# A change to a kernel

A Trainium2 kernel in raw Bass. Each change is traced through the code before it is run; then its result is given, and at the end why.

## The inputs

From the reference program:

~~~python
kernel_name = 'mk_adj_ffn_d1_adj_r2_f2d2fd'
~~~

The reference program's inputs, by name, type and shape:

~~~text
x: float32 [10000, 128]
adj: float32 [10000, 10000]
L0_gnn_item_feat: float32 [10000, 128]
L0_gnn_W_item: float32 [128, 128]
L0_gnn_b_item: float32 [128]
L0_gnn_W_user: float32 [128, 128]
L0_gnn_b_user: float32 [128]
L0_ffn_W_ih: float32 [512, 128]
L0_ffn_W_hh: float32 [512, 128]
L0_ffn_b_ih: float32 [512]
L0_ffn_b_hh: float32 [512]
L0_ffn_W_lin: float32 [2, 128]
L0_ffn_b_lin: float32 [2]
L0_ffn_fw_att: float32 [1, 128]
L0_ffn_bw_att: float32 [1, 128]
~~~

## The kernel

This version passes the check below. Parts that the changes do not touch are left out, as marked.

~~~python
from contextlib import ExitStack
import concourse.bass as bass
from concourse import mybir
P = 128
N = 10000
HID = 128
NB = 20
BW = N // NB
CH = N // P
TAIL = N - CH * P
STACK = (0, 32, 64)
STACKED = STACK[-1] + TAIL
PIECES = 20
# ... lines 14 to 16 left out
RAW = 4
CUT = 4
HALF = 2
HALVES = 2 * PIECES
LAST = PIECES - 1
assert PIECES % RAW == 0 and HALVES % CUT == 0 and SIZES[LAST] < MAXC == 2 * HALF
SUB = 4
SW = BW // SUB
HB = BW // 2
# ... lines 26 to 29 left out
K = 250
L = N // K
W = L
STEPS = W + L
KG = K // 2
HL = L // 2
PAIRS = L // 2
SLOTS = K + 1
XC = 256
ROW = XC + 2
WHOLE = BW // L
assert BW - WHOLE * L == HL
OUTS = 25
OW = N // OUTS
# ... lines 44 to 49 stand in the diff
T_BANK = (4, 5)
D_BANK = (6, 7)
# ... lines 52 to 61 stand in the diff
    f32 = mybir.dt.float32
    f32r = mybir.dt.float32r
    i32 = mybir.dt.int32
    ALU = mybir.AluOpType
    ACT = mybir.ActivationFunctionType
    ds = bass.ds
    x1_dram = nc.dram_tensor("x1_copy", (P, N), f32).ap()
    ctx = ExitStack()
    with ctx:
# ... lines 71 to 76 left out
        u = sb("u", [P, L * SLOTS])
        centre = sb("centre", [P, P])
        ident = sb("ident", [P, P])
# ... lines 80 to 85 left out
        bu = sb("bu", [P, 1])
        wx = sb("wx", [P, 4 * HID])
        wx_hi = sb("wx_hi", [P, 4 * HID], f32r)
        wx_lo = sb("wx_lo", [P, 4 * HID], f32r)
        wh = sb("wh", [P, 4 * HID])
# ... lines 91 to 103 left out
        wd = sb("wd", [P, HID])
# ... lines 105 to 113 left out
        xb = sb("xb", [P, 2, BW], f32, first)
        v = sb("v", [P, BW], f32, first)
        normed = sb("normed", [P, SUB * HID], f32, first)
# ... lines 117 to 119 left out
        rl = un_bb[:, 0:BW]
        moments = sb("moments", [SW, SUB, 6], f32, first)
# ... lines 122 to 126 left out
        rstd = sb("rstd", [SW, SUB], f32, first)
        shift_rows = sb("shift_rows", [SW, SUB], f32, first)
# ... lines 129 to 131 left out
        psG = pb("psG", [P, 2, 512], first)
        psT = pb("psT", [P, SUB * HID], first)
        psV = pb("psV", [P, 512], first)
# ... lines 135 to 137 left out
        u_hi = sb("u_hi", [P, L * ROW], f32r)
        u_lo = sb("u_lo", [P, L * ROW], f32r)
        hist = sb("hist", [P, L, K])
        C = sb("C", [P, K])
        go = sb("go", [P, 2, 2 * KG])
# ... lines 143 to 168 left out
        psZ = pb("psZ", [P, 8, 512])
# ... lines 170 to 183 left out
        halves_done = sem("halves_done")
# ... lines 185 to 187 left out
        prep = sem("prep")
# ... lines 189 to 198 left out
        ln_moments = sem("ln_moments")
# ... lines 200 to 203 left out
        ln_scale = sem("ln_scale")
        ln_normed = sem("ln_normed")
        ln_back = sem("ln_back")
        u_ready = sem("u_ready")
        x1_back = sem("x1_back")
        end_relu = sem("end_relu")
        end_x1 = sem("end_x1")
        end_rows = sem("end_rows")
        end_normed_a = sem("end_normed_a")
        end_normed_v = sem("end_normed_v")
        end_back = [sem("end_back0"), sem("end_back1")]
        end_u01 = sem("end_u01")
        end_u_a = sem("end_u_a")
        end_u_v = sem("end_u_v")
        special = sem("special")
        pads = sem("pads")
        hi2_ready = sem("hi2_ready")
        lo2_ready = sem("lo2_ready")
        z0_ready = [sem("z0_a"), sem("z0_b")]
        z1_ready = [sem("z1_a"), sem("z1_b")]
        t0_ready = [sem("t0_a"), sem("t0_b")]
        t1_ready = [sem("t1_a"), sem("t1_b")]
        parts = [sem("parts_a"), sem("parts_b")]
        c_ready = [sem("c_a"), sem("c_b")]
        th_ready = [sem("th_a"), sem("th_b")]
# ... lines 229 to 274 left out
        def steps_view():
            return u[:, :].rearrange("p (l s) -> p s l", s=SLOTS)
# ... lines 277 to 291 left out
        def zb(g, bank, par):
            return psZ[:, 2 * par + bank, :].rearrange("p (q s) -> p q s", s=XC)[:, :, g * KG:(g + 1) * KG]
# ... lines 294 to 297 left out
        def tb(g, j, n=1):
            return psZ[:, T_BANK[g], j * KG:(j + n) * KG]
        def group(t, g):
            return t[:, g * KG:(g + 1) * KG]
        block = ctx.enter_context(nc.Block())
        @block.sync
        def _(sp):
# ... lines 305 to 308 left out
            def load_block(j, wait=True, move=True, prefetch=True, items={}):
                for r in range(PIECES):
                    for h in range(2):
                        landed = raw_in[2 * (r % RAW) + h]
                        n, at = half_cols(r, h)
# ... lines 314 to 356 left out
        def _(pool):
# ... lines 358 to 375 left out
            for at in STACK:
                pool.tensor_copy(item_tail[:, at:at + TAIL], u[:, L + CH * P:L + N]).then_inc(item_tail_ready, 1)
            with nc.gpsimd.Fori(1, 2 * NB - 1) as m:
                inv_std(m)
            pool.wait_ge(u_ready, 1)
            pool.tensor_copy(by_step(0, HL, 0, 1), by_step(HL, L, 1, 2)).then_inc(special, 1)
            pool.tensor_copy(by_step(HL, L, 0, 1), by_step(0, HL, 2, 3)).then_inc(special, 1)
            inv_std(2 * NB - 1)
            pool.wait_ge(end_u_v, 1)
            pool.tensor_copy(u_head[:, :], by_step(0, L, 1, 2)).then_inc(special, 1)
            pool.memset(run[:, 0, 0, :], 0.0).then_inc(run_ready, 1)
            pool.memset(cum_head[:, 0:1], 0.0).then_inc(head_x, 1)
            pool.wait_ge(special, 3)
# ... lines 389 to 392 left out
            def move_special(a, b, s):
                for t in (u_hi, u_lo):
                    pool.tensor_copy(slot(t, a, a + HL, 1), slot(t, b, b + HL, s)).then_inc(special, 1)
# ... lines 396 to 398 left out
            pool.wait_ge(z1_ready[0], HL + 1)
            move_special(0, HL, 2)
            pool.wait_ge(z1_ready[0], 2 * HL + 1)
# ... lines 402 to 405 left out
            pool.tensor_copy(x1[:, HL:L], x1[:, 2 * L:2 * L + HL]).then_inc(head_x, 1)
            pool.wait_ge(h_ready[0], W)
            pool.wait_ge(h_ready[1], W)
            pool.tensor_copy(cap_h[:, 2:K - 1], hist[:, L - 1, 3:K]).then_inc(cap_h_ready, 1)
# ... lines 410 to 413 left out
            def write_y(i, par):
                rows = y[:, :].rearrange("p (k l) -> p l k", l=L)[:, ds(2 * i, 2), :]
                pool.tensor_tensor(rows, own[:, par, :, :], run_c[:, par, :, :], ALU.add).then_inc(y_ready, 1)
            def sums(i, par, reset=False):
# ... lines 418 to 430 left out
                rows = x1[:, :].rearrange("p (k l) -> p l k", l=L)[:, ds(2 * i, 2), :]
                pool.tensor_tensor(own[:, par, :, :], hist[:, ds(2 * i, 2), :], rows, ALU.add).then_inc(base_ready, 1)
# ... lines 433 to 442 left out
            pool.wait_ge(h_ready[0], W + HL)
            pool.tensor_copy(cap_h[:, 1:2], hist[:, HL - 1, 0:1]).then_inc(cap_h_ready, 1)
            pool.tensor_copy(cap_h[:, 0:1], hist[:, HL - 1, 2:3]).then_inc(cap_h_ready, 1)
# ... lines 446 to 462 left out
        def _(act):
            act.dma_start(wi[:, :], w_itemT).then_inc(wi_in, 16)
            act.dma_start(bi_row[:, :], b_item[0:1, :]).then_inc(bi_in, 16)
            act.dma_start(xb[:, 0, :], xT[:, cols(0)]).then_inc(x_in[0], 16)
            act.dma_start(wu[:, :], w_userT).then_inc(wu_in, 16)
            act.dma_start(bu[:, :], b_user).then_inc(wu_in, 16)
            act.wait_ge(const_ready, 7)
            nc.scalar.activation(normed[0:1, 0:1], ones[0:1, 0:1], ACT.Copy)
            def late_loads(r):
                if r == 0:
                    act.dma_start(wx[:, :], w_ihT).then_inc(wx_in, 16)
# ... lines 474 to 476 left out
                if r == 2:
                    act.dma_start(xb[:, 1, :], xT[:, cols(1)]).then_inc(x_in[1], 16)
                if r == 4:
                    act.dma_start(wh[:, :], w_hhT).then_inc(w_in, 16)
                if r == 6:
                    act.dma_start(wl[:, :], w_linT).then_inc(w_in, 16)
                if r == 7:
                    act.dma_start(bl[:, :], b_lin[0:1, :].to_broadcast([P, 2])).then_inc(w_in, 16)
# ... lines 485 to 488 left out
            def relu(j):
                act.wait_ge(halves_done, HALVES * (j + 1))
                nc.scalar.activation(rl[:, :], psG[:, j % 2, 0:BW], ACT.Relu, bias=bu[:, 0:1])\
                    .then_inc(relu_done, 1)
            def normalise(m):
                act.wait_ge(ln_scale, m + 1)
                for s in range(SUB):
                    last = nc.scalar.activation(normed[0:SW, s * HID:(s + 1) * HID], psT[0:SW, s * HID:(s + 1) * HID],
                                                ACT.Identity, bias=shift_rows[:, s:s + 1], scale=rstd[:, s:s + 1])
                last.then_inc(ln_normed, 1)
            def out_v(m):
                act.wait_ge(ln_back, m + 1)
                nc.scalar.activation(v[:, :], psV[:, 0:BW], ACT.Copy).then_inc(v_ready, 1)
            def out_u(m, odd, pair):
# ... lines 503 to 506 left out
                nc.scalar.activation(steps[:, ds(first + 2 * BW // L * pair, WHOLE), :],
                                     psV[:, a:b].rearrange("p (s l) -> p s l", l=L), ACT.Copy, bias=1.0)
                half, a = (slice(HL, L), 0) if odd else (slice(0, HL), WHOLE * L)
                nc.scalar.activation(steps[:, ds(1 + WHOLE + 2 * BW // L * pair, 1), half],
                                     psV[:, a:a + HL].unsqueeze(1), ACT.Copy, bias=1.0).then_inc(u_ready, 1)
            def split_hi(j, r, h, wait=True):
                s = 2 * r + h
                n, at = half_cols(r, h)
# ... lines 515 to 517 left out
                if wait or s >= CUT:
                    act.wait_ge(halves_done, HALVES * j + (s - CUT + 1))
                nc.scalar.activation(a_hi[:, s % CUT, 0:n], raw[:, r % RAW, at:at + n], ACT.Copy)\
# ... lines 521 to 543 left out
            def item_hi_part(q):
                act.wait_ge(item_sum, q + 1)
                n = min(4, CH + 1 - 4 * q) * HID
                src = u[:, L + 4 * q * P:L + 4 * q * P + n] if q < QUADS - 1 else sq[:, 0:n]
                nc.scalar.activation(item_hi[:, 4 * q * HID:4 * q * HID + n], src, ACT.Copy)\
                    .then_inc(item_hi_ready, 1)
            item_hi_part(0)
            body(0, wait=False, has2=False, items=True)
            with nc.scalar.Fori(0, NB // 2 - 1) as i:
# ... lines 553 to 590 stand in the diff
                if bank == 0:
                    act.wait_ge(z0_ready[g], n + 1)
                    nc.scalar.activation(tb(g, 0, 2).rearrange("p (q k) -> p q k", k=KG), zb(g, 0, par), ACT.Tanh)\
                        .then_inc(t0_ready[g], 1)
                else:
                    act.wait_ge(z1_ready[g], n + 1)
                    nc.scalar.activation(go[:, g, :].rearrange("p (q k) -> p q k", k=KG), zb(g, 1, par), ACT.Tanh)\
                        .then_inc(t1_ready[g], 1)
            def cell_tanh(n, g):
                act.wait_ge(c_ready[g], n + 1)
                nc.scalar.activation(tb(g, 3), group(C, g), ACT.Tanh, scale=0.5).then_inc(th_ready[g], 1)
            def scale_gated(i, par):
# ... lines 603 to 605 left out
                nc.scalar.activation(mgh[:, par, :, :], gh[:, par, :, :], ACT.Copy, scale=mbw[:, 0:1])\
                    .then_inc(mgh_ready, 1)
            def scale_run(i, par):
# ... lines 609 to 611 left out
                nc.scalar.activation(run_c[:, par, :, :], run[:, par, :, :], ACT.Copy, scale=dfb[:, 0:1])\
                    .then_inc(run_c_ready, 1)
            def lstm(n, par, extra=None):
                gate_pair(n, 0, 0, par)
                gate_pair(n, 0, 1, par)
                gate_pair(n, 1, 0, par)
                cell_tanh(n, 0)
                gate_pair(n, 1, 1, par)
                if extra is not None:
                    extra()
                cell_tanh(n, 1)
# ... lines 623 to 632 stand in the diff
                    lstm(4 * i + r, r % 2, lambda: input_hi(4 * i + r + 1))
            for n in range(W // 2 - 4, W // 2):
                lstm(n, n % 2, lambda: input_hi((n + 1) % PAIRS))
            with nc.scalar.Fori(W // 8, W // 4) as i:
                for r in range(4):
                    lstm(4 * i + r, r % 2)
            for r in range(3):
                lstm(W + r, r % 2)
            lstm_pair(0, 0)
# ... lines 642 to 648 left out
            nc.scalar.activation(shift[:, :], cum[:, 0:K], ACT.Identity, scale=dfb[:, 0:1], bias=total[:, 0:1])\
# ... lines 650 to 652 left out
            with act.If(redo > 0):
                act.wait_ge(out_done, 16 * OUTS)
                act.dma_start(x1, x1_dram).then_inc(g_x1, 16)
                with nc.scalar.Fori(0, N) as t:
                    act.wait_ge(g_z, t + 1)
                    nc.scalar.activation(g_gt[:, :], psZ[:, 0, 0:4], ACT.Tanh).then_inc(g_t, 1)
                    act.wait_ge(g_c, t + 1)
                    nc.scalar.activation(g_tanh[:, :], g_C[:, :], ACT.Tanh, scale=0.5).then_inc(g_th, 1)
# ... lines 661 to 665 left out
        def _(pe):
            def to_rows(m, par):
                if not (isinstance(m, int) and m == 0):
                    pe.wait_ge(ln_normed, m)
                for s in range(SUB):
                    last = pe.transpose(psT[0:SW, s * HID:(s + 1) * HID], xb[:, par, s * SW:(s + 1) * SW], ident[:, :])
                last.then_inc(ln_rows, 1)
            def to_columns(m, reader=None, count=0):
                pe.wait_ge(ln_normed, m + 1)
                if reader is not None:
                    pe.wait_ge(reader, count)
                for s in range(SUB):
                    last = pe.transpose(psV[:, s * SW:(s + 1) * SW], normed[0:SW, s * HID:(s + 1) * HID],
                                        ident[0:SW, 0:SW])
                last.then_inc(ln_back, 1)
            def body(j, par, has2=True, has1=True, items=False):
                bank = psG[:, par, 0:BW]
                for r in range(PIECES):
# ... lines 684 to 687 left out
                    for h in range(2):
                        s = 2 * r + h
                        pe.wait_ge(lo_ready, HALVES * j + s + 1)
                        for i in range(half_cols(r, h)[0] // BW):
                            c = STARTS[r] + h * HALF + i
                            if c == CH:
                                last = pe.matmul(bank, item_hi[0:STACKED, c * HID:(c + 1) * HID],
# ... lines 695 to 702 left out
                            last = pe.matmul(bank, w_lo, hi, start=False, stop=False)
                        last.then_inc(halves_done, 1)
# ... lines 705 to 729 left out
                    if has1 and r == AT["back1"]:
                        to_columns(2 * j + 1, u_ready if has2 else v_ready, j if has2 else 1)
            def item_quad(q):
# ... lines 733 to 740 left out
                for c in range(4 * q, min(4 * q + 4, CH + 1)):
                    rows = P if c < CH else STACKED
                    columns = u[:, L + c * P:L + (c + 1) * P] if c < CH else item_tail[:, :]
                    last = pe.matmul(psI[0:rows, q % 2, (c % 4) * HID:(c % 4 + 1) * HID], columns, wi[:, :],
                                     start=True, stop=True)
                last.then_inc(item_psum, 1)
# ... lines 747 to 753 left out
            with nc.tensor.Fori(0, NB // 2 - 1) as i:
                body(2 * i + 1, 1)
                body(2 * i + 2, 0)
            body(NB - 1, 1, has1=False)
            def from_input_f32(n, g, row):
                for bank in range(2):
                    for j in range(2):
                        q = 2 * bank + j
                        if n == 0 and q == 1:
                            continue
                        at = j * XC + g * KG
                        last = pe.matmul(psZ[:, 2 * n + bank, at:at + KG], wx[:, q * HID:(q + 1) * HID],
                                         u[:, row * SLOTS + g * KG:row * SLOTS + (g + 1) * KG],
# ... lines 767 to 796 stand in the diff
                    hi, lo = (t[:, ds(row * ROW + late, XC)] for t in (u_hi, u_lo))
                    z = psZ[:, 2 * par + q // 2, (q % 2) * XC:(q % 2 + 1) * XC]
                    if part == 0:
                        pe.matmul(z, w_hi, hi, start=(q % 2 == 0), stop=False, skip_group_check=True)
                    if part == 1:
                        pe.matmul(z, w_hi, lo, start=False, stop=False, skip_group_check=True)
                    if part == 2:
                        pe.matmul(z, w_lo, hi, start=False, stop=False, skip_group_check=True)
            def from_state(n, g, row, par):
                pe.wait_ge(h_ready[g], n)
                for bank in range(2):
                    if g == 1:
                        pe.wait_ge((t0_ready, t1_ready)[bank][0], n + 1)
                    for j in range(2):
                        q = 2 * bank + j
                        at = j * XC + g * KG
                        last = pe.matmul(psZ[:, 2 * par + bank, at:at + KG], wh[:, q * HID:(q + 1) * HID],
                                         hist[:, row, g * KG:(g + 1) * KG], start=False, stop=True,
                                         skip_group_check=True)
                    last.then_inc((z0_ready, z1_ready)[bank][g], 1)
            def logits(row, par, half):
                pe.matmul(psZ[:, D_BANK[par], half * K:(half + 1) * K], wd[:, :], hist[:, row, :],
                          start=True, stop=True).then_inc(d_ready, 1)
            def lstm(n, row, par, next_row, late=0, lo=None, logit=None):
                from_state(n, 0, row, par)
                if next_row is not None:
                    if lo is not None:
                        pe.wait_ge(lo2_ready, lo)
                    pe.wait_ge(t1_ready[1], n)
                    from_input(PASSES[:BETWEEN], next_row, 1 - par, late)
                from_state(n, 1, row, par)
                if logit is not None:
                    logit()
                if next_row is not None:
                    from_input(PASSES[BETWEEN:], next_row, 1 - par, late)
            def lstm_pair(i, par):
                for half in range(2):
                    n = W + 2 * i + half + 1
                    if half == 0 and not (isinstance(i, int) and i < 2):
# ... lines 836 to 853 stand in the diff
                for r in range(4):
                    lstm(4 * i + r, 4 * i + r - 1, r % 2, 4 * i + r + 1, lo=2 * i + (r + 1) // 2)
            for n in range(W - 4, W - 1):
                lstm(n, n - 1, n % 2, n + 1, lo=(n + 1) // 2)
            pe.wait_ge(special, 5)
            pe.wait_ge(lo2_ready, PAIRS)
            lstm(W - 1, W - 2, 1, 0, 1)
            lstm(W, W - 1, 0, 1, 1)
            pe.wait_ge(wd_ready, 2)
            pe.wait_ge(head_h, 1)
            pe.matmul(psZ[:, D_BANK[1], 0:L], wd[:, :], h_head[:, :], start=True, stop=True).then_inc(head_d, 1)
# ... lines 865 to 870 left out
            pe.wait_ge(special, 7)
# ... lines 872 to 877 left out
            def add_up(w, columns, at, first=False, last=False):
                return pe.matmul(psZ[:, SUM_BANK[at], 0:K], w[:, :], columns, start=first, stop=last,
                                 skip_group_check=True)
            def add_total(columns, first=False, last=False):
                return pe.matmul(psZ[:, TOT_BANK, 0:K], ident[:, :], columns, start=first, stop=last)
            pe.wait_ge(t1_ready[0], STEPS)
            pe.wait_ge(t1_ready[1], STEPS)
            pe.wait_ge(run_ready, 2 * PAIRS - 1)
            add_up(ident, hist[:, L - 2, :], 0, first=True)
# ... lines 887 to 895 left out
            add_up(ident, last_row(x1, L - 2), 0, last=True).then_inc(row_sums, 1)
            pe.wait_ge(gated, PAIRS + 1)
            add_total(gh[:, 1, 1, :], last=True).then_inc(totals, 1)
# ... lines 899 to 901 left out
            add_up(ident, last_row(x1, L - 1), 1, last=True).then_inc(row_sums, 1)
            pe.wait_ge(check, 5)
            pe.matmul(psZ[:, OK_BANK, 0:1], ones[:, :], okmin[:, :], start=True, stop=True).then_inc(ok_sum, 1)
            pe.wait_ge(flag_ready, 1)
            redo = pe.value_load(flag[0:1, 0:1], min_val=0, max_val=1)
            with pe.If(redo > 0):
                pe.wait_ge(g_restored, 2)
                with nc.tensor.Fori(0, K) as k:
                    with nc.tensor.Fori(0, L) as l:
                        pe.wait_ge(g_h, k * L + l + 1)
                        for q in range(4):
# ... lines 913 to 915 left out
                            last = pe.matmul(psZ[:, 0, q:q + 1], wh[:, q * HID:(q + 1) * HID], g_H[:, :],
                                             start=False, stop=True)
                        last.then_inc(g_z, 1)
# ... lines 919 to 924 left out
        def _(dve):
            def stats(m):
                dve.wait_ge(ln_rows, m + 1)
                for s in range(SUB):
                    dve.bn_stats(moments[:, s, :], psT[0:SW, s * HID:(s + 1) * HID]).then_inc(ln_moments, 1)
            def pair_up(m):
                dve.wait_ge(ln_moments, SUB * (m + 1))
                dve.tensor_tensor(mean_gap[:, :], moments[:, :, 1], moments[:, :, 4], ALU.subtract).then_inc(ln_pair, 1)
                dve.tensor_tensor(spread[:, :], moments[:, :, 2], moments[:, :, 5], ALU.add).then_inc(ln_pair, 1)
                dve.tensor_tensor(mean_sum[:, :], moments[:, :, 1], moments[:, :, 4], ALU.add).then_inc(ln_pair, 1)
            def eps(m):
                dve.wait_ge(ln_pair, 3 * (m + 1))
                dve.tensor_tensor(gap_sq[:, :], mean_gap[:, :], mean_gap[:, :], ALU.mult).then_inc(ln_terms, 1)
                dve.tensor_scalar(spread[:, :], spread[:, :], 1.0 / HID, EPS, ALU.mult, ALU.add).then_inc(ln_terms, 1)
                dve.wait_ge(ln_terms, 2 * (m + 1))
                dve.scalar_tensor_tensor(var[:, :], gap_sq[:, :], 0.25, spread[:, :], ALU.mult, ALU.add)\
                    .then_inc(ln_eps, 1)
            def row_scale(m):
                dve.wait_ge(ln_rstd, m + 1)
                dve.scalar_tensor_tensor(shift_rows[:, :], mean_sum[:, :], -0.5, rstd[:, :], ALU.mult, ALU.mult)\
                    .then_inc(ln_scale, 1)
            def add_relu(j):
                dve.wait_ge(relu_done, j + 1)
                dve.tensor_tensor(xb[:, j % 2, :], xb[:, j % 2, :], rl[:, :], ALU.add).then_inc(x1_ready, 1)
            def split_lo(j, r, h):
                s = 2 * r + h
                n, at = half_cols(r, h)
                dve.wait_ge(hi_ready, HALVES * j + s + 1)
                tail = s == HALVES - 1
                m = n - BW if tail else n
                last = dve.tensor_tensor(a_lo[:, s % CUT, 0:m], raw[:, r % RAW, at:at + m],
                                         a_hi[:, s % CUT, 0:m].bitcast(f32), ALU.subtract)
                if tail:
                    mid = slice(STACK[1], STACK[1] + TAIL)
                    last = dve.tensor_tensor(a_hi[mid, s % CUT, m:n], raw[mid, r % RAW, at + m:at + n],
                                             a_hi[mid, s % CUT, m:n].bitcast(f32), ALU.subtract)
                last.then_inc(lo_ready, 1)
            def item_sum_part(q):
# ... lines 963 to 971 left out
                dve.memset(sq[:, 0:n * HID], 0.0).then_inc(prep, 1)
                dve.wait_ge(prep, 1)
                for c0, c1, a, b in ((0, n - 1, 0, P), *((n - 1, n, a, a + TAIL) for a in STACK)):
                    dve.tensor_tensor(sq[a:b, c0 * HID:c1 * HID].rearrange("p (c h) -> p c h", h=HID),
                                      psI[a:b, q % 2, c0 * HID:c1 * HID].rearrange("p (c h) -> p c h", h=HID),
                                      bi[a:b, :].unsqueeze(1).to_broadcast([b - a, c1 - c0, HID]), ALU.add)\
                        .then_inc(item_sum if a == STACK[-1] else prep, 1)
                dve.wait_ge(prep, 4)
            def item_lo_part(q):
# ... lines 981 to 983 left out
                last = dve.tensor_tensor(item_lo[:, 4 * q * HID:(4 * q + n) * HID], src,
                                         item_hi[:, 4 * q * HID:(4 * q + n) * HID].bitcast(f32), ALU.subtract)
                if q == QUADS - 1:
                    low = slice(STACK[-1], STACKED)
                    own_hi = item_hi[low, CH * HID:(CH + 1) * HID]
                    last.then_inc(prep, 1)
                    dve.wait_ge(prep, 5)
                    last = dve.tensor_tensor(own_hi, sq[low, (n - 1) * HID:n * HID], own_hi.bitcast(f32), ALU.subtract)
                last.then_inc(item_ready, 1)
            def prepare(r):
                if r == PREP["wx"]:
                    dve.wait_ge(wx_psum, 1)
                    for q0, q1, by in ((0, 2, 0.5), (2, 3, 1.0), (3, 4, 0.5)):
                        dve.tensor_scalar(wx[:, q0 * HID:q1 * HID], psW[:, q0 * HID:q1 * HID], by, None, ALU.mult)\
                            .then_inc(prep, 1)
                if r == PREP["wh"]:
                    dve.wait_ge(w_in, 16 * 5)
                    for q0, q1, by in ((0, 2, 0.25), (2, 3, 0.5), (3, 4, 0.25)):
                        dve.tensor_scalar(wh[:, q0 * HID:q1 * HID], wh[:, q0 * HID:q1 * HID], by, None, ALU.mult)\
                            .then_inc(prep, 1)
                if r == PREP["small"]:
                    dve.tensor_tensor(wdc[:, :], wl[:, 1:2], wl[:, 0:1], ALU.subtract).then_inc(prep, 1)
                    dve.tensor_tensor(thr0[:, :], bl[:, 0:1], bl[:, 1:2], ALU.subtract).then_inc(prep, 1)
                    dve.tensor_scalar(hfw[:, :], fwc[:, :], 0.5, None, ALU.mult).then_inc(prep, 1)
                    dve.tensor_scalar(mbw[:, :], bwc[:, :], -0.5, None, ALU.mult).then_inc(prep, 1)
                if r == PREP["wx_hi"]:
                    dve.wait_ge(prep, 15)
                    dve.tensor_scalar(wx_hi[:, :], wx[:, :], 1.0, None, ALU.mult).then_inc(prep, 1)
                    dve.tensor_tensor(dfb[:, :], hfw[:, :], mbw[:, :], ALU.add).then_inc(dfb_ready, 1)
                if r == PREP["wx_lo"]:
                    dve.wait_ge(prep, 16)
                    dve.tensor_tensor(wx_lo[:, :], wx[:, :], wx_hi[:, :].bitcast(f32), ALU.subtract).then_inc(prep, 1)
                if r == PREP["wd"]:
                    dve.wait_ge(dfb_ready, 1)
                    dve.tensor_scalar(dfd[:, :], ident[:, :], dfb[:, 0:1], None, ALU.mult).then_inc(dfd_ready, 1)
                    dve.tensor_scalar(thr[:, :], thr0[:, :], 2.0, None, ALU.mult).then_inc(wd_ready, 1)
                    dve.tensor_scalar(wd[:, :], ones[:, :], wdc[:, 0:1], None, ALU.mult).then_inc(wd_ready, 1)
            def body(j, has2=True, has1=True, items=False):
                for r in range(PIECES):
# ... lines 1023 to 1030 left out
                    if items and r == FIRST["stats"]:
                        stats(0)
                        pair_up(0)
                        eps(0)
                    if items and r == FIRST["scale"]:
                        row_scale(0)
# ... lines 1037 to 1040 left out
                    if has2 and r == AT["pair2"]:
                        pair_up(2 * j)
                    if has2 and r == AT["eps2"]:
                        eps(2 * j)
                    if has2 and r == AT["scale2"]:
                        row_scale(2 * j)
                    if has1 and r == AT["stats1"]:
                        stats(2 * j + 1)
                    if has1 and r == AT["pair1"]:
                        pair_up(2 * j + 1)
                    if has1 and r == AT["eps1"]:
                        eps(2 * j + 1)
                    if has1 and r == AT["scale1"]:
                        row_scale(2 * j + 1)
            dve.wait_ge(bi_psum, 1)
            dve.tensor_copy(bi[:, :], psW[:, 0:HID]).then_inc(bi_ready, 1)
            dve.wait_ge(bi_ready, 1)
            item_sum_part(0)
            item_sum_part(1)
            item_lo_part(0)
            body(0, has2=False, items=True)
# ... lines 1062 to 1094 stand in the diff
                    .then_inc(parts[g], 1)
            def input_product(n, g):
                dve.wait_ge(t1_ready[g], n + 1)
                dve.scalar_tensor_tensor(ig[:, g, :], tb(g, 0), 1.0, go[:, g, 0:KG], ALU.add, ALU.mult)\
                    .then_inc(parts[g], 1)
            def cell(n, g):
                dve.wait_ge(parts[g], 2 * n)
                dve.scalar_tensor_tensor(group(C, g), tb(g, 2), 0.5, ig[:, g, :], ALU.mult, ALU.add)\
                    .then_inc(c_ready[g], 1)
            def state(n, g, row):
                dve.wait_ge(th_ready[g], n + 1)
                dve.scalar_tensor_tensor(hist[:, row, g * KG:(g + 1) * KG], go[:, g, KG:2 * KG], 1.0, tb(g, 3),
                                         ALU.add, ALU.mult).then_inc(h_ready[g], 1)
            def lstm(n, row):
                forget_product(n, 0)
                input_product(n, 0)
                cell(n, 0)
                forget_product(n, 1)
                state(n, 0, row)
                input_product(n, 1)
                cell(n, 1)
                state(n, 1, row)
            def gate(i, par):
                dve.wait_ge(d_ready, 2 * i + 2)
                if not (isinstance(i, int) and i < 2):
                    dve.wait_ge(run_ready, 2 * i - 1)
                    dve.wait_ge(mgh_ready, i - 1)
                d = psZ[:, D_BANK[par], 0:2 * K].rearrange("p (s k) -> p s k", k=K)
                dve.scalar_tensor_tensor(gh[:, par, :, :], d, thr[:, 0:1], hist[:, ds(2 * i, 2), :],
                                         ALU.is_gt, ALU.mult).then_inc(gated, 1)
            def lstm_pair(i, par):
# ... lines 1126 to 1141 stand in the diff
                    lstm(4 * i + r, 4 * i + r)
            dve.wait_ge(h_ready[0], W)
            dve.tensor_copy(h_head[:, :], hist[:, :, 1]).then_inc(head_h, 1)
            dve.wait_ge(c_ready[0], W)
            dve.wait_ge(c_ready[1], W)
            dve.tensor_copy(cap_c[:, 2:K - 1], C[:, 3:K]).then_inc(cap_ready, 1)
            dve.wait_ge(wd_ready, 2)
            lstm(W, 0)
            lstm(W + 1, 1)
            dve.wait_ge(head_d, 1)
            dve.scalar_tensor_tensor(gh_head[:, :], psZ[:, D_BANK[1], 0:L], thr[:, 0:1], h_head[:, :],
                                     ALU.is_gt, ALU.mult).then_inc(head_steps, 1)
# ... lines 1154 to 1159 left out
            dve.scalar_tensor_tensor(y_head[:, :], gh_head[:, :], mbw[:, 0:1], h_head[:, :], ALU.mult, ALU.add)\
# ... lines 1161 to 1163 left out
            dve.scalar_tensor_tensor(y_head[:, :], cum_head[:, 0:L], dfb[:, 0:1], y_head[:, :], ALU.mult, ALU.add)\
# ... lines 1165 to 1172 left out
            dve.wait_ge(c_ready[0], W + HL)
            dve.tensor_copy(cap_c[:, 1:2], C[:, 0:1]).then_inc(cap_ready, 1)
            dve.tensor_copy(cap_c[:, 0:1], C[:, 2:3]).then_inc(cap_ready, 1)
# ... lines 1176 to 1181 left out
            def gate_row(half):
                dve.scalar_tensor_tensor(gh[:, 1, half, :], psZ[:, D_BANK[1 - half], 0:K], thr[:, 0:1],
                                         hist[:, L - 2 + half, :], ALU.is_gt, ALU.mult).then_inc(gated, 1)
# ... lines 1185 to 1223 left out
            dve.wait_ge(c_ready[0], STEPS)
            dve.wait_ge(c_ready[1], STEPS)
# ... lines 1226 to 1228 left out
            dve.tensor_tensor(dif[:, 0:K - 1], hist[:, L - 1, 0:K - 1], cap_h[:, :], ALU.subtract).then_inc(check, 1)
            dve.tensor_tensor(dif[:, K - 1:], C[:, 0:K - 1], cap_c[:, :], ALU.subtract).then_inc(check, 1)
            dve.wait_ge(check, 2)
            dve.tensor_tensor(dif[:, :], dif[:, :], dif[:, :], ALU.mult).then_inc(check, 1)
# ... lines 1233 to 1240 left out
            dve.tensor_scalar(y[:, 2 * L:2 * L + HL], y[:, HL:L], shift_ps[:, 0:1], None, ALU.add).then_inc(head_out, 1)
# ... lines 1242 to 1248 left out
            dve.tensor_scalar(flag[:, :], psZ[:, OK_BANK, 0:1], float(P) - 0.5, None, ALU.is_lt).then_inc(flag_ready, 1)
            dve.wait_ge(flag_ready, 1)
            redo = dve.value_load(flag[0:1, 0:1], min_val=0, max_val=1)
            with dve.If(redo > 0):
                dve.wait_ge(out_done, 16 * OUTS)
                head_hi, head_lo = (slot(t, 0, L, 1).rearrange("p l s -> p (l s)") for t in (u_hi, u_lo))
                dve.tensor_scalar(head_hi, u_head[:, :], 1.0, None, ALU.mult).then_inc(g_restored, 1)
# ... lines 1256 to 1277 left out
                with nc.vector.Fori(0, NB) as f:
                    rows = g_hist_rows[:, ds(f * BW, BW)]
# ... lines 1280 to 1294 left out
                    dve.tensor_tensor(x1[:, ds(f * BW, BW)], rows, x1[:, ds(f * BW, BW)], ALU.add).then_inc(g_out, 1)
                dve.wait_ge(g_out, 4 * NB + 1)
# ... lines 1297 to 1299 left out
                with nc.vector.Fori(0, OUTS) as f:
                    rows = y[:, ds(f * OW, OW)]
                    dve.tensor_scalar(rows, rows, total[:, 0:1], None, ALU.add).then_inc(g_final, 1)
# ... lines 1303 to 1331 left out
~~~

## The check

Each version is built for the chip and then run in the instruction-level simulator with its race detector on. The run must end, and the outputs must be finite and agree with the reference within bounds. A version can fail by a data race, a semaphore race, a deadlock, NaN or inf, wrong values, a read of memory that it has not written, or a refusal by the build. The simulator fills memory that was never written with NaN and refuses most reads of bytes that still belong to an earlier tile.

## Change 1, to the kernel above

~~~diff
--- before.py
+++ after.py
@@ -44,6 +44,7 @@
 PASSES = [(q, part) for q in range(4) for part in range(3)]
 HI_ONLY = [(q, part) for part in (0, 2) for q in range(4)]
 LO_ONLY = [(q, 1) for q in range(4)]
+KEEP_WARM = 8
 BETWEEN = 4
 HANDOVER_TOL = 2.0 ** -19
 assert K * L == N and OW % L == 0 and L % 8 == 0 and OW >= 3 * L
@@ -52,10 +53,10 @@
 SUM_BANK, TOT_BANK = (0, 3), 1
 SHIFT_BANK, OK_BANK = 4, 2
 CHECK_AFTER = 15
+PREP = dict(wx=8, wh=10, small=11, wx_hi=12, wx_lo=13, wd=14)
 AT = dict(relu=1, x1=2, bias=2, rows2=3, stats2=4, pair2=5, eps2=5, scale2=6, norm2=7, back2=8, out2=10,
           rows1=12, stats1=13, pair1=14, eps1=14, scale1=15, norm1=16, back1=17, out1=19,
           store=7, load=11, wx=10)
-PREP = dict(wx=8, wh=10, small=11, wx_hi=12, wx_lo=13, wd=14)
 FIRST = dict(rows=0, stats=1, scale=2, norm=3, back=4, out=5, bias=7)
 def program(nc, xT, itemT, adj_main, adj_tail, w_itemT, b_item, w_userT, b_user, w_ihT, w_hhT,
             b_ih, b_hh, w_linT, b_lin, fw, bw, out):
@@ -553,38 +554,6 @@
                 body(2 * i + 1, odd=0, pair=i)
                 body(2 * i + 2, odd=1, pair=i)
             body(NB - 1, has1=False, odd=0, pair=NB // 2 - 1)
-            act.wait_ge(halves_done, HALVES * NB)
-            for h in range(2):
-                nc.scalar.activation(rl[:, h * HB:(h + 1) * HB], psG[:, 1, h * HB:(h + 1) * HB], ACT.Relu,
-                                     bias=bu[:, 0:1]).then_inc(end_relu, 1)
-            def first_gates(g):
-                act.wait_ge(z0_ready[g], 1)
-                nc.scalar.activation(tb(g, 0), psZ[:, 0, g * KG:(g + 1) * KG], ACT.Tanh).then_inc(t0_ready[g], 1)
-                act.wait_ge(z1_ready[g], 1)
-                nc.scalar.activation(go[:, g, :].rearrange("p (q k) -> p q k", k=KG), zb(g, 1, 0), ACT.Tanh)\
-                    .then_inc(t1_ready[g], 1)
-            def first_cell_tanh(g):
-                act.wait_ge(c_ready[g], 1)
-                nc.scalar.activation(tb(g, 3), group(C, g), ACT.Tanh, scale=0.5).then_inc(th_ready[g], 1)
-            first_gates(0)
-            first_cell_tanh(0)
-            act.wait_ge(ln_scale, 2 * NB)
-            for s in range(2):
-                nc.scalar.activation(normed[0:SW, s * HID:(s + 1) * HID], psT[0:SW, s * HID:(s + 1) * HID],
-                                     ACT.Identity, bias=shift_rows[:, s:s + 1], scale=rstd[:, s:s + 1])\
-                    .then_inc(end_normed_a, 1)
-            act.wait_ge(end_back[0], 1)
-            whole = psT[:, HL:HL + 6 * L].rearrange("p (s l) -> p s l", l=L)
-            slots = steps_view()
-            nc.scalar.activation(slots[:, K - 11:K - 5, 0:2], whole[:, :, 0:2], ACT.Copy, bias=1.0).then_inc(end_u01, 1)
-            nc.scalar.activation(slots[:, K - 11:K - 6, 2:L], whole[:, 0:5, 2:L], ACT.Copy, bias=1.0)
-            nc.scalar.activation(slots[:, K - 6:K - 5, 2:HB - HL - 5 * L], whole[:, 5:6, 2:HB - HL - 5 * L],
-                                 ACT.Copy, bias=1.0)
-            act.wait_ge(end_u_v, 1)
-            first_gates(1)
-            first_cell_tanh(1)
-            nc.scalar.activation(slots[:, K - 12:K - 11, HL:L], psT[:, 0:HL].unsqueeze(1), ACT.Copy, bias=1.0)\
-                .then_inc(end_u_a, 1)
             def input_hi(m):
                 nc.scalar.activation(pair_of(u_hi, m, ROW), pair_of(u, m, SLOTS), ACT.Copy).then_inc(hi2_ready, 1)
             def gate_pair(n, g, bank, par):
@@ -623,10 +592,49 @@
             def lstm_pair(i, par):
                 lstm(W + 2 * i + 3, 1, lambda: scale_gated(i, par))
                 lstm(W + 2 * i + 4, 0, lambda: scale_run(i, par))
+            act.wait_ge(halves_done, HALVES * NB)
+            for h in range(2):
+                nc.scalar.activation(rl[:, h * HB:(h + 1) * HB], psG[:, 1, h * HB:(h + 1) * HB], ACT.Relu,
+                                     bias=bu[:, 0:1]).then_inc(end_relu, 1)
+            def first_gates(g):
+                act.wait_ge(z0_ready[g], 1)
+                nc.scalar.activation(tb(g, 0), psZ[:, 0, g * KG:(g + 1) * KG], ACT.Tanh).then_inc(t0_ready[g], 1)
+                act.wait_ge(z1_ready[g], 1)
+                nc.scalar.activation(go[:, g, :].rearrange("p (q k) -> p q k", k=KG), zb(g, 1, 0), ACT.Tanh)\
+                    .then_inc(t1_ready[g], 1)
+            def first_cell_tanh(g):
+                act.wait_ge(c_ready[g], 1)
+                nc.scalar.activation(tb(g, 3), group(C, g), ACT.Tanh, scale=0.5).then_inc(th_ready[g], 1)
+            first_gates(0)
+            first_cell_tanh(0)
+            act.wait_ge(ln_scale, 2 * NB)
+            for s in range(2):
+                nc.scalar.activation(normed[0:SW, s * HID:(s + 1) * HID], psT[0:SW, s * HID:(s + 1) * HID],
+                                     ACT.Identity, bias=shift_rows[:, s:s + 1], scale=rstd[:, s:s + 1])\
+                    .then_inc(end_normed_a, 1)
+            gate_pair(1, 0, 0, 1)
+            gate_pair(1, 0, 1, 1)
+            act.wait_ge(end_back[0], 1)
+            whole = psT[:, HL:HL + 6 * L].rearrange("p (s l) -> p s l", l=L)
+            slots = steps_view()
+            nc.scalar.activation(slots[:, K - 11:K - 5, 0:2], whole[:, :, 0:2], ACT.Copy, bias=1.0).then_inc(end_u01, 1)
+            nc.scalar.activation(slots[:, K - 11:K - 6, 2:L], whole[:, 0:5, 2:L], ACT.Copy, bias=1.0)
+            nc.scalar.activation(slots[:, K - 6:K - 5, 2:HB - HL - 5 * L], whole[:, 5:6, 2:HB - HL - 5 * L],
+                                 ACT.Copy, bias=1.0)
+            act.wait_ge(end_u_v, 1)
+            input_hi(1)
+            first_gates(1)
+            cell_tanh(1, 0)
+            first_cell_tanh(1)
+            nc.scalar.activation(slots[:, K - 12:K - 11, HL:L], psT[:, 0:HL].unsqueeze(1), ACT.Copy, bias=1.0)\
+                .then_inc(end_u_a, 1)
             act.wait_ge(special, 2)
             act.wait_ge(dfb_ready, 1)
-            input_hi(1)
-            for r in range(1, 4):
+            gate_pair(1, 1, 0, 1)
+            gate_pair(1, 1, 1, 1)
+            input_hi(2)
+            cell_tanh(1, 1)
+            for r in range(2, 4):
                 lstm(r, r % 2, lambda: input_hi(r + 1))
             with nc.scalar.Fori(1, W // 8 - 1) as i:
                 for r in range(4):
@@ -767,30 +775,6 @@
                                          start=(j == 0 and g == 0), stop=False, skip_group_check=True)
                     if n == 0:
                         last.then_inc((z0_ready, z1_ready)[bank][g], 1)
-            pe.wait_ge(prep, 17)
-            pe.wait_ge(u_ready, NB - 1)
-            pe.wait_ge(special, 2)
-            from_input_f32(0, 0, 0)
-            from_input_f32(1, 0, 1)
-            for h, rows in enumerate((psT, psV)):
-                pe.wait_ge(end_x1, h + 1)
-                if h == 0:
-                    pe.wait_ge(ln_normed, 2 * NB - 1)
-                for s in range(2):
-                    at = h * HB + s * SW
-                    last = pe.transpose(rows[0:SW, s * HID:(s + 1) * HID], xb[:, 1, at:at + SW], ident[:, :])
-                last.then_inc(end_rows, 1)
-            pe.wait_ge(end_relu, 2)
-            for s in range(2):
-                pe.wait_ge(end_normed_v, s + 1)
-                last = pe.transpose(psG[:, 1, s * SW:(s + 1) * SW], normed[0:SW, (2 + s) * HID:(3 + s) * HID],
-                                    ident[0:SW, 0:SW])
-            last.then_inc(end_back[1], 1)
-            pe.wait_ge(end_normed_a, 2)
-            for s in range(2):
-                last = pe.transpose(psT[:, s * SW:(s + 1) * SW], normed[0:SW, s * HID:(s + 1) * HID],
-                                    ident[0:SW, 0:SW])
-            last.then_inc(end_back[0], 1)
             def from_input(passes, row, par, late=0):
                 for q, part in passes:
                     w_hi, w_lo = (w[:, q * HID:(q + 1) * HID] for w in (wx_hi, wx_lo))
@@ -836,18 +820,45 @@
                         pe.wait_ge(gated, i - 1)
                     lstm(n, 2 * i + half, 1 - half, 2 * i + half + 2, 1,
                          logit=lambda: logits(2 * i + half, par, half))
+            pe.wait_ge(prep, 17)
+            pe.wait_ge(u_ready, NB - 1)
+            pe.wait_ge(special, 2)
+            from_input_f32(0, 0, 0)
+            from_input_f32(1, 0, 1)
+            for h, rows in enumerate((psT, psV)):
+                pe.wait_ge(end_x1, h + 1)
+                if h == 0:
+                    pe.wait_ge(ln_normed, 2 * NB - 1)
+                for s in range(2):
+                    at = h * HB + s * SW
+                    last = pe.transpose(rows[0:SW, s * HID:(s + 1) * HID], xb[:, 1, at:at + SW], ident[:, :])
+                last.then_inc(end_rows, 1)
+            pe.wait_ge(end_relu, 2)
+            for _ in range(KEEP_WARM):
+                pe.matmul(psG[:, 1, 0:P], ident[:, :], ident[:, :], start=True, stop=True)
+            from_state(1, 0, 0, 1)
+            for s in range(2):
+                pe.wait_ge(end_normed_v, s + 1)
+                last = pe.transpose(psG[:, 1, s * SW:(s + 1) * SW], normed[0:SW, (2 + s) * HID:(3 + s) * HID],
+                                    ident[0:SW, 0:SW])
+            last.then_inc(end_back[1], 1)
+            pe.wait_ge(end_normed_a, 2)
+            for s in range(2):
+                last = pe.transpose(psT[:, s * SW:(s + 1) * SW], normed[0:SW, s * HID:(s + 1) * HID],
+                                    ident[0:SW, 0:SW])
+            last.then_inc(end_back[0], 1)
             pe.wait_ge(end_u01, 2)
             pe.wait_ge(t1_ready[0], 1)
             from_input_f32(0, 1, 0)
+            pe.wait_ge(t1_ready[0], 2)
             from_input_f32(1, 1, 1)
-            from_state(1, 0, 0, 1)
-            from_state(1, 1, 0, 1)
             pe.wait_ge(pads, 2)
             pe.wait_ge(t1_ready[1], 1)
             pe.wait_ge(hi2_ready, 1)
             from_input(HI_ONLY, 2, 0)
             pe.wait_ge(lo2_ready, 1)
             from_input(LO_ONLY, 2, 0)
+            from_state(1, 1, 0, 1)
             for n in range(2, 4):
                 lstm(n, n - 1, n % 2, n + 1, lo=(n + 1) // 2)
             with nc.tensor.Fori(1, W // 4 - 1) as i:
@@ -1062,33 +1073,6 @@
             with nc.vector.Fori(1, NB - 1) as j:
                 body(j)
             body(NB - 1, has1=False)
-            for h in range(2):
-                dve.wait_ge(end_relu, h + 1)
-                dve.tensor_tensor(xb[:, 1, h * HB:(h + 1) * HB], xb[:, 1, h * HB:(h + 1) * HB],
-                                  rl[:, h * HB:(h + 1) * HB], ALU.add).then_inc(end_x1, 1)
-            for h, rows in enumerate((psT, psV)):
-                dve.wait_ge(end_rows, h + 1)
-                for s in range(2):
-                    dve.bn_stats(moments[:, 2 * h + s, :], rows[0:SW, s * HID:(s + 1) * HID]).then_inc(ln_moments, 1)
-            pair_up(2 * NB - 1)
-            eps(2 * NB - 1)
-            def first_cell(g):
-                dve.wait_ge(t1_ready[g], 1)
-                dve.scalar_tensor_tensor(group(C, g), tb(g, 0), 1.0, go[:, g, 0:KG], ALU.add, ALU.mult)\
-                    .then_inc(c_ready[g], 1)
-            first_cell(0)
-            dve.wait_ge(halves_done, HALVES * NB)
-            for t in (u_hi, u_lo):
-                pad = t[:, :].rearrange("p (l s) -> p l s", s=ROW)[:, :, SLOTS:ROW]
-                dve.tensor_scalar(pad, ident[:, 0:1].unsqueeze(1).to_broadcast([P, L, ROW - SLOTS]), 0.0, None,
-                                  ALU.mult).then_inc(pads, 1)
-            row_scale(2 * NB - 1)
-            dve.wait_ge(ln_scale, 2 * NB)
-            for s in range(2, SUB):
-                dve.tensor_scalar(normed[0:SW, s * HID:(s + 1) * HID], psV[0:SW, (s - 2) * HID:(s - 1) * HID],
-                                  rstd[:, s:s + 1], shift_rows[:, s:s + 1], ALU.mult, ALU.add)\
-                    .then_inc(end_normed_v, 1)
-            slots = steps_view()
             def forget_product(n, g):
                 dve.wait_ge(t0_ready[g], n + 1)
                 dve.scalar_tensor_tensor(tb(g, 2), tb(g, 1), 1.0, group(C, g), ALU.add, ALU.mult)\
@@ -1126,16 +1110,51 @@
                 lstm(W + 2 * i + 2, 2 * i + 2)
                 gate(i, par)
                 lstm(W + 2 * i + 3, 2 * i + 3)
+            for h in range(2):
+                dve.wait_ge(end_relu, h + 1)
+                dve.tensor_tensor(xb[:, 1, h * HB:(h + 1) * HB], xb[:, 1, h * HB:(h + 1) * HB],
+                                  rl[:, h * HB:(h + 1) * HB], ALU.add).then_inc(end_x1, 1)
+            for h, rows in enumerate((psT, psV)):
+                dve.wait_ge(end_rows, h + 1)
+                for s in range(2):
+                    dve.bn_stats(moments[:, 2 * h + s, :], rows[0:SW, s * HID:(s + 1) * HID]).then_inc(ln_moments, 1)
+            pair_up(2 * NB - 1)
+            eps(2 * NB - 1)
+            def first_cell(g):
+                dve.wait_ge(t1_ready[g], 1)
+                dve.scalar_tensor_tensor(group(C, g), tb(g, 0), 1.0, go[:, g, 0:KG], ALU.add, ALU.mult)\
+                    .then_inc(c_ready[g], 1)
+            first_cell(0)
+            dve.wait_ge(halves_done, HALVES * NB)
+            for t in (u_hi, u_lo):
+                pad = t[:, :].rearrange("p (l s) -> p l s", s=ROW)[:, :, SLOTS:ROW]
+                dve.tensor_scalar(pad, ident[:, 0:1].unsqueeze(1).to_broadcast([P, L, ROW - SLOTS]), 0.0, None,
+                                  ALU.mult).then_inc(pads, 1)
             state(0, 0, 0)
+            row_scale(2 * NB - 1)
+            dve.wait_ge(ln_scale, 2 * NB)
+            for s in range(2, SUB):
+                dve.tensor_scalar(normed[0:SW, s * HID:(s + 1) * HID], psV[0:SW, (s - 2) * HID:(s - 1) * HID],
+                                  rstd[:, s:s + 1], shift_rows[:, s:s + 1], ALU.mult, ALU.add)\
+                    .then_inc(end_normed_v, 1)
+            slots = steps_view()
             dve.wait_ge(end_back[1], 1)
             whole = psG[:, 1, HB - 6 * L:HB].rearrange("p (s l) -> p s l", l=L)
             dve.tensor_scalar(slots[:, K - 5:K + 1, 0:2], whole[:, :, 0:2], 1.0, None, ALU.add).then_inc(end_u01, 1)
             dve.tensor_scalar(slots[:, K - 5:K + 1, 2:L], whole[:, :, 2:L], 1.0, None, ALU.add)
             dve.tensor_scalar(slots[:, K - 6:K - 5, L - (HB - 6 * L):L], psG[:, 1, 0:HB - 6 * L].unsqueeze(1), 1.0,
                               None, ALU.add).then_inc(end_u_v, 1)
+            forget_product(1, 0)
+            input_product(1, 0)
+            cell(1, 0)
             first_cell(1)
+            state(1, 0, 1)
             state(0, 1, 0)
-            for r in range(1, 4):
+            forget_product(1, 1)
+            input_product(1, 1)
+            cell(1, 1)
+            state(1, 1, 1)
+            for r in range(2, 4):
                 lstm(r, r)
             with nc.vector.Fori(1, W // 4) as i:
                 for r in range(4):
~~~

### Trace

1. The hunks, in order.
 - Constants: adds `KEEP_WARM = 8` and moves `PREP` above `AT` with the same values.
 - ACT: the handover block moves below the helper definitions. `gate_pair(1, 0, 0, 1)` and `gate_pair(1, 0, 1, 1)` come before `act.wait_ge(end_back[0], 1)`, and `input_hi(1)` follows `act.wait_ge(end_u_v, 1)`. `cell_tanh(1, 0)` precedes `first_cell_tanh(1)`; the rest of step 1 and `input_hi(2)` follow, and the loop starts at 2. Touches tb (banks 4, 5), z banks 2, 3, go, u, u_hi.
 - PE: the block moves; eight identity matmuls go into psG bank 1; `from_state(1, 0, 0, 1)` comes before the transposes and `from_state(1, 1, 0, 1)` after `LO_ONLY`; adds `pe.wait_ge(t1_ready[0], 2)`.
 - DVE: the block moves; `state(0, 0, 0)` goes ahead of `row_scale`; step 1 is interleaved with the end of step 0; the loop starts at 2. Touches C, hist rows 0 and 1, tb, parts, h_ready.

2. Names. `gate_pair`, `cell_tanh`, `input_hi`, `from_state`, `forget_product`, `cell` and `state` are now all defined before use. `PREP` and `AT` are independent literals. Closed.

3. Does the new order deadlock? PE's `from_state(1, 0, 0, 1)` waits `h_ready[0]` at 1. DVE gives that in `state(0, 0, 0)`, which needs `th_ready[0]` at 1 from ACT's `first_cell_tanh(0)`, ahead of ACT's wait on `ln_scale`. DVE then does `row_scale` and normalises; ACT normalises and runs the two gate pairs on `z0_ready[0]` and `z1_ready[0]` at 2, both from PE. PE's transposes wait only for normed. `t1_ready[0]` at 2 comes before ACT's wait on `end_back[0]`, which PE raises before it waits for `t1_ready[0]`. No cycle among the printed lines.

4. Counts. `parts[0]` reaches 2 through one forget and one input product, and `cell(1, 0)` waits for 2. `hi2_ready` gets m = 1, 2, then 3, 4 from r = 2, 3, the same sequence as before. `c_ready`, `th_ready` and `h_ready` each gain one per group per step.

5. PSUM flags of step 1. Does the early group-0 state matmul spoil group 1? `from_input_f32(1, 0, 1)` carries `start` for j = 0, g = 0 and clears the bank's bits; it sets columns 0..124 and 256..380. `from_state` adds on those columns. Group 1's later input matmul has `start=False` and finds columns 125..249 and 381..505 clear, so it overwrites. The Trainium skill (PSUM) states this rule. Values hold.

6. Bank collisions. ACT reads banks 2 and 3 in the group-0 gate pairs; PE's next write there is `from_input_f32(1, 1, 1)`, behind `t1_ready[0]` at 2. `from_state(1, 1, ...)` follows on PE. `HI_ONLY` writes banks 0 and 1 behind `t1_ready[1]` at 1. For bank 4, DVE's forget product starts after `t0_ready[0]` = 2, when ACT has moved to bank 3 and go; `cell_tanh(1, 0)` writes bank 4 only after `c_ready[0]` = 2. For bank 5, `gate_pair(1, 1, 0, 1)` is behind `h_ready[1]` = 1 through PE. Closed.

7. The warm-up matmuls write psG bank 1 after `pe.wait_ge(end_relu, 2)`, so ACT has finished reading it. The next reader is DVE, after `end_back[1]`, and PE's transposes overwrite columns 0..249 first. Fp32 identity operands into fp32 PSUM, 128 columns, are legal. Closed.

8. go and C. `gate_pair(1, 0, 1, 1)` overwrites `go[:, 0, :]`; the last reader, `state(0, 0, 0)`, precedes it through `h_ready[0]` and `z1_ready[0]`. `forget_product(1, 0)` reads C written by `first_cell(0)`: that write went through `c_ready[0]` to ACT and back by `t0_ready[0]`. Group 1 runs alike.

9. Early hist rows. `state(1, 0, 1)` needs `th_ready[0]` = 2, which follows ACT's wait on `end_back[0]`, so PE has finished with normed. `state(0, 0, 0)` is earlier only relative to `row_scale` and normalising. The allocation close is left out; no clash is shown.

10. `input_hi(1)` is `nc.scalar.activation(pair_of(u_hi, m, ROW), pair_of(u, m, SLOTS), ACT.Copy)`. The body of `pair_of` is left out, but PE's use of row 2 after `hi2_ready` = 1 and `lo=(n + 1) // 2` put pair 1 at rows 2 and 3. Who writes those bytes of u?
 - Slot 0 comes from Pool, `special` 1 and 2. ACT's own `act.wait_ge(special, 2)` is now later, but PE waited for `special` 2 before `from_input_f32(0, 0, 0)`, whose `z0_ready[0]` ACT waited on. Ordered.
 - Slots K-5..K and the top of slot K-6 come from DVE, covered by `end_u_v`.
 - Slots 239..243, rows 2..39, come from ACT: `slots[:, K - 11:K - 6, 2:L]`, with no increment. Slot 244, rows 2..29 (250 - 20 - 200 = 30), comes from the next ACT instruction, also with no increment.
 - Slot 238's late write covers rows 20..39, so not this pair.

11. Do these two ACT writes finish before `input_hi(1)` reads rows 2 and 3 of slots 239..244? Between them stands only `act.wait_ge(end_u_v, 1)`. That comes from DVE after `end_back[1]`, which PE raises from normed; nothing in that chain depends on the two writes. `end_u01` is on the earlier activation, rows 0 and 1 only. So only ACT's issue order is left. The Trainium skill (VectorE) warns of stale same-engine reads, including a ScalarE accumulator output used as the next scale; for plain ACT tile data it gives no measurement, but it promises no order either.

12. Does this kernel rely on issue order for a read after write elsewhere? DVE waits on its own `parts` before `cell`, on `prep` after its memset, and on `flag_ready`; Pool waits for its own `special`. In the old code, `input_hi(1)` came after `first_gates(1)` and `first_cell_tanh(1)`. There `t1_ready[1]`, raised by a later ACT instruction, went to DVE's `first_cell(1)` and came back as `c_ready[1]`, a round trip behind the two writes. The new place lacks it. `input_hi(2)` is still after that round trip, so only pair 1 is exposed.

13. Weighing: counts, banks, flags and progress hold. The riskiest new access is ACT's read of u rows 2 and 3 just after its own unsignalled writes, with no completion wait between. It is met on every schedule by a detector that does not take issue order as completion. If the detector treats ACT as ordered within itself, the version should pass. The forecast is a data race on u.

Verdict before the run: it fails with a data race (chance of passing: 27 in 100).

### Result

The version failed with a data race.

~~~text
RaceCondition: Single-core race (core 0)
READ(u) without proper synchronization with prior op WRITE(u) which is Activation instruction #1079, but this READ is only synchronized with Activation instructions through #1075.
Prior Instruction I-1884 : ACT Activation out=[dt.float32@u_set+741:[[10040, 128], [1, 5], [251, 38]]] in=[dt.float32@psT_set+22:[[512, 128], [40, 5], [1, 38]], 1, 1, 0] func=ActivationFunctionType.Copy 
Current Instruction I-1887 : ACT Activation wait:S[end_u_v]>=1 out=[dt.float32r@u_hi_set+516:[[10320, 128], [258, 2], [1, 251]]] in=[dt.float32@u_set+502:[[10040, 128], [1, 502]], 0, 1, 0] func=ActivationFunctionType.Copy  update:S[hi2_ready]++1
~~~

## Trying a fix

Steps 11 and 12 of the trace found this fault. ACT #1079 writes 5 slots by 38 rows from u+741 = 2*251+239; input_hi(1) reads 502 elements from u+502, synchronised only through #1075. It needs the t1_ready[1] to c_ready[1] round trip, so it belongs after first_cell_tanh(1).

~~~diff
--- before.py
+++ after.py
@@ -623,8 +623,8 @@
                                  ACT.Copy, bias=1.0)
             act.wait_ge(end_u_v, 1)
-            input_hi(1)
             first_gates(1)
             cell_tanh(1, 0)
             first_cell_tanh(1)
+            input_hi(1)
             nc.scalar.activation(slots[:, K - 12:K - 11, HL:L], psT[:, 0:HL].unsqueeze(1), ACT.Copy, bias=1.0)\
                 .then_inc(end_u_a, 1)
~~~

After first_cell_tanh(1) ACT has waited for c_ready[1] = 1, which DVE raises only after t1_ready[1] from an ACT instruction behind both writes to u. PE's wait for hi2_ready is met before ACT needs z0_ready[1] = 2, so no cycle arises, and the order of hi2_ready counts stays. The remaining risk is a hidden clash of the early state(1, 0, 1) with left-out allocations, or a race in later lines; it looks moderate. Chance of passing: 82 in 100.

The patched version passed the check.

The run confirms that the moved read closes the race and that the new order ends with right values; it was not run on a chip. The patch cures the fault: `c_ready[1]` covers both unsignalled copies. It gives up issuing `input_hi(1)` ahead of `first_gates(1)`. "It needs the t1_ready[1] to c_ready[1] round trip" is too narrow: increments on both copies and an ACT wait for them would also serve.

## Why change 1 failed

The rule, from the message: ACT issue order alone does not order its read after its own write. Before the change, the wait for `c_ready[1]` in `first_cell_tanh(1)` stood between the two copies and `input_hi(1)`. The run does not settle whether a chip would read stale bytes here: the Trainium skill's VectorE page measures stale same-engine reads for VectorE tiles and for a ScalarE accumulator output used as the next `scale`, and this read is of a plain ScalarE tile.

The trace in hindsight. Steps 10 to 12 decided it, and they hold. Step 11 left open whether issue order suffices on ACT; the result closes that for the checker. Step 12's reading of the lost round trip through `c_ready[1]` agrees with the code, and the patched version restores it. That version keeps the order cleared in steps 5 to 8, so no further fault shows in the simulator there. Step 10 inferred the body of `pair_of` from its use; the printed read from 502 confirms it. Step 9 rested on left-out allocation lines; the passing run shows no clash there.

To carry over. When a ScalarE read is moved earlier past a cross-engine round trip, list its own engine's earlier writes to those bytes and find, for each, a semaphore wait or an explicit drain that implies its completion.
